# A change to a kernel

A Trainium2 kernel in Tile for eight cores. Each change is traced through the code before it is run; then its result is given, and at the end why.

## The inputs

From the reference program:

~~~python
kernel_name = 'mk_seq_postln_d2_jaxref_r4_bee1ac'
~~~

The reference program's inputs, by name, type and shape, before any split over the cores:

~~~text
L0_attn_x: bfloat16 [4, 1024, 512]
L0_attn_wq: bfloat16 [512, 512]
L0_attn_wk: bfloat16 [512, 512]
L0_attn_wv: bfloat16 [512, 512]
L0_attn_wo: bfloat16 [512, 512]
L0_attn_bo: bfloat16 [512]
L0_ffn_W1: bfloat16 [2048, 512]
L0_ffn_b1: bfloat16 [2048]
L0_ffn_W2: bfloat16 [512, 2048]
L0_ffn_b2: bfloat16 [512]
L1_attn_Wq: bfloat16 [512, 512]
L1_attn_bq: bfloat16 [512]
L1_attn_Wk: bfloat16 [512, 512]
L1_attn_bk: bfloat16 [512]
L1_attn_Wv: bfloat16 [512, 512]
L1_attn_bv: bfloat16 [512]
L1_attn_Wo: bfloat16 [512, 512]
L1_attn_bo: bfloat16 [512]
L1_ffn_W0: bfloat16 [2048, 512]
L1_ffn_bias0: bfloat16 [2048]
L1_ffn_W1: bfloat16 [512, 2048]
L1_ffn_bias1: bfloat16 [512]
~~~

## The kernel

This version passes the check below. Parts that the changes do not touch are left out, as marked.

~~~python
import math
import numpy as np
from concourse import mybir, bass
from concourse.libnrt import get_dma_mask_from_physical, PhysicalAddress, logical_to_physical_core_id
F32 = mybir.dt.float32
BF = mybir.dt.bfloat16
FP16 = mybir.dt.float16
ALU = mybir.AluOpType
AF = mybir.ActivationFunctionType
AX = mybir.AxisListType
GROUPS = [list(range(8))]
ALL8 = ("core_a", "core_b", "hbm")
def input_shard_spec():
    return {
        "L0_attn_x": (("core_a", "core_b"), None, None),
        "L0_attn_wq": (None, "hbm"),
        "L0_attn_wk": (None, "hbm"),
        "L0_attn_wv": (None, "hbm"),
        "L0_ffn_W1": (ALL8, None),
        "L0_ffn_W2": (None, ALL8),
        "L1_attn_Wq": (ALL8, None),
        "L1_attn_Wk": (ALL8, None),
# ... lines 23 to 27 left out
class Peers:
    def __init__(self, tc):
        self.tc = tc
    def arms(self):
        return self.tc.SwitchCoreId([mybir.EngineType.Pool], n=128)
    @staticmethod
    def target(arm, rank):
        d = logical_to_physical_core_id(
            arm.logical - arm.logical % 8 + rank, arm.node_id_4, trn_type="TRN2")
        mask = get_dma_mask_from_physical(int(arm) % 128, d)
        return PhysicalAddress.from_phys(d), mask
    @staticmethod
    def incoming(arm, ranks):
        n = 0
        base = arm.logical - arm.logical % 8
        for r in ranks:
            s = logical_to_physical_core_id(base + r, arm.node_id_4, trn_type="TRN2")
            d = logical_to_physical_core_id(arm.logical, arm.node_id_4, trn_type="TRN2")
            n += bin(get_dma_mask_from_physical(s, d)).count("1")
        return n
def kernel(tc, ins, outs):
    nc = tc.nc
    out = outs[0]
    pid = nc.partition_id()
    half = pid % 2
    PE, ACT, DVE, POOL, SP = nc.tensor, nc.scalar, nc.vector, nc.gpsimd, nc.sync
    SCALE = 1.0 / math.sqrt(32.0)
    MAGIC = 12582912.0
    peers = Peers(tc)
    decay = np.exp(-np.arange(1024, dtype=np.float64) / 1024.0)
    dk = decay.reshape(2, 2, 2, 128).transpose(1, 3, 0, 2).reshape(2, 128, 4)
    dec_dram = nc.inline_tensor(
        np.ascontiguousarray(np.concatenate([dk, 1e-6 / dk], axis=2).astype(np.float32)), name="decay_tab")
    eye = np.eye(128, dtype=np.float32)
    bf = mybir.dt.np(BF)
    eyeb_dram = nc.inline_tensor(eye.astype(bf), name="eyeb_tab")
    cm = np.where(np.arange(128)[:, None] <= np.arange(128)[None, :], 3.0e38, 0.0)
    cm_dram = nc.inline_tensor(np.ascontiguousarray(np.concatenate([cm, cm], axis=1)).astype(bf), name="cmask_tab")
    bm = np.zeros((128, 132), dtype=np.float32)
    for j in range(4):
        bm[j * 32:(j + 1) * 32, j * 32:(j + 1) * 32] = 1.0
        bm[j * 32:(j + 1) * 32, 128 + j] = 1.0
    f32_dram = nc.inline_tensor(np.ascontiguousarray(np.concatenate([eye, bm, bm], axis=1)), name="f32_tab")
    with tc.sbuf_pool(name="const", bufs=1) as cst, \
         tc.sbuf_pool(name="wts", bufs=1) as wp, \
         tc.psum_pool(name="ps", bufs=1) as pp, \
         tc.manual_schedule(engines={mybir.EngineType.PE, mybir.EngineType.Activation, mybir.EngineType.DVE}):
        at_cm = tc.sbuf_pool(name="attn", bufs=1)
        at = at_cm.__enter__()
        def psS(shape, dt, name):
            return pp.tile(shape, dt, tag="s", bufs=2, name=name)
        def psA(shape, dt, name):
            return pp.tile(shape, dt, tag="a", bufs=2, name=name)
        def psM(shape, dt, name):
            return pp.tile(shape, dt, tag="m", bufs=2, name=name)
        xin = at.tile([128, 8, 512], BF, name="xin")
        xd = ins["L0_attn_x"]
        def load_x(eng, t0, n):
            eng.dma_start(out=xin[:, t0:t0 + n, :],
                          in_=xd[0, t0 * 128:(t0 + n) * 128, :].rearrange("(t p) d -> p t d", p=128))
        wq = at.tile([128, 4, 256], BF, name="wq")
        wk = at.tile([128, 4, 256], BF, name="wk")
        wv = at.tile([128, 4, 256], BF, name="wv")
        w1n = at.tile([128, 2, 512], BF, name="w1n")
        w2n = at.tile([128, 4, 256], BF, name="w2n")
        qkn = wp.tile([128, 512], BF, name="qkn")
        von = wp.tile([128, 512], BF, name="von")
        f0n = wp.tile([128, 2, 512], BF, name="f0n")
        f1n = wp.tile([128, 4, 256], BF, name="f1n")
        identb = cst.tile([128, 128], BF, name="identb")
        cmask = cst.tile([128, 2, 128], BF, name="cmask")
        f32t = cst.tile([128, 392], F32, name="f32t")
        identf = f32t[:, 0:128]
        bmask = f32t[:, 128:392].rearrange("p (a b) -> p a b", a=2)
        def load_c(eng, tl, nm):
            eng.dma_start(out=tl[:], in_=ins[nm][:, :].rearrange("(c p) d -> p c d", p=128))
        load_x(SP, 0, 2)
        ACT.dma_start(out=identb[:], in_=eyeb_dram[:, :])
        load_x(ACT, 2, 2)
        load_c(SP, wk, "L0_attn_wk")
        load_c(ACT, wq, "L0_attn_wq")
        load_c(SP, w1n, "L0_ffn_W1")
        load_c(ACT, w2n, "L0_ffn_W2")
        load_c(SP, wv, "L0_attn_wv")
        SP.dma_start(out=f32t[:], in_=f32_dram[:, :])
        SP.dma_start(out=cmask[:].rearrange("p a b -> p (a b)"), in_=cm_dram[:, :])
        load_x(SP, 4, 2)
        load_x(SP, 6, 2)
        SP.dma_start(out=qkn[0:64, :], in_=ins["L1_attn_Wq"][:, :])
        SP.dma_start(out=qkn[64:128, :], in_=ins["L1_attn_Wk"][:, :])
        SP.dma_start(out=von[0:64, :], in_=ins["L1_attn_Wv"][:, :])
        SP.dma_start(out=von[64:128, :], in_=ins["L1_attn_Wo"][:, :])
        load_c(SP, f0n, "L1_ffn_W0")
        load_c(SP, f1n, "L1_ffn_W1")
        bst = cst.tile([36, 128], BF, name="bstage")
        SP.dma_start(out=bst[0:16, :], in_=ins["L0_ffn_b1"][:].rearrange("(c p) -> c p", p=128))
        SP.dma_start(out=bst[16:32, :], in_=ins["L1_ffn_bias0"][:].rearrange("(c p) -> c p", p=128))
        SP.dma_start(out=bst[32:36, :], in_=ins["L1_attn_bq"][:].rearrange("(c p) -> c p", p=128))
        wo = wp.tile([128, 4, 512], BF, name="wo")
        wod = ins["L0_attn_wo"]
        SP.dma_start(out=wo[:, 0:2, :], in_=wod[bass.ds(half * 256, 256), :].rearrange("(c p) d -> p c d", p=128))
        SP.dma_start(out=wo[:, 2:4, :], in_=wod[bass.ds(256 - half * 256, 256), :].rearrange("(c p) d -> p c d", p=128))
        xown = wp.tile([128, 4, 512], BF, name="xown")
        for q in range(2):
            SP.dma_start(out=xown[:, 2 * q:2 * q + 2, :],
                         in_=xd[0, bass.ds(half * 256 + q * 512, 256), :].rearrange("(t p) d -> p t d", p=128))
        brow = cst.tile([1, 5, 512], BF, name="brow")
        for i, nm in enumerate(("L0_attn_bo", "L1_attn_bk", "L1_attn_bv", "L1_attn_bo", "L1_ffn_bias1")):
            SP.dma_start(out=brow[:, i, :], in_=ins[nm][None, :])
        b2bc = cst.tile([128, 512], BF, name="b2bc")
        SP.dma_start(out=b2bc[:], in_=ins["L0_ffn_b2"][:].partition_broadcast(128))
        dtab = cst.tile([128, 8], F32, name="dtab")
        SP.dma_start(out=dtab[:], in_=dec_dram[bass.ds(half, 1), :, :].rearrange("o p c -> (o p) c"))
        ACT.preload_act_table_set("natural_log_exp_and_others")
        ones = cst.tile([128, 512], BF, name="ones")
        DVE.memset(ones[:], 1.0)
        onesf = cst.tile([128, 128], F32, name="onesf")
        DVE.memset(onesf[:], 1.0)
        epsc = cst.tile([128, 3], F32, name="epsc")
        DVE.memset(epsc[:, 0:1], 1e-5)
        DVE.memset(epsc[:, 1:2], MAGIC)
        DVE.memset(epsc[:, 2:3], -0.5)
        def warm(n):
            pw = psA([128, 512], F32, "warm")
            for _ in range(n):
                PE.matmul(pw[:], lhsT=ones[:, 0:128], rhs=ones[:], start=True, stop=True)
        warm(7)
        xT = at.tile([128, 4, 1024], BF, name="xT")
        QT = at.tile([128, 2, 1024], BF, name="QT")
        KT = at.tile([128, 2, 1024], BF, name="KT")
        V = at.tile([128, 8, 256], BF, name="V")
        def make_xT(t, eng):
            pt = psM([128, 4, 128], BF, "xtp")
            for c in range(4):
                PE.transpose(pt[:, c, :], xin[:, t, c * 128:(c + 1) * 128], identb[:])
            eng(xT[:, :, t * 128:(t + 1) * 128], pt[:])
        def proj_T(dst, w, g, hf, eng):
            ps = psM([128, 512], F32, "projT")
            for c in range(4):
                PE.matmul(ps[:], lhsT=w[:, c, g * 128:(g + 1) * 128],
                          rhs=xT[:, c, hf * 512:(hf + 1) * 512], start=(c == 0), stop=(c == 3))
            eng(dst[:, g, hf * 512:(hf + 1) * 512], ps[:])
        def proj_V(t0, eng):
            ps = psM([128, 2, 256], F32, "projV")
            for t in range(2):
                for c in range(4):
                    PE.matmul(ps[:, t, :], lhsT=xT[:, c, (t0 + t) * 128:(t0 + t + 1) * 128],
                              rhs=wv[:, c, :], start=(c == 0), stop=(c == 3))
            eng(V[:, t0:t0 + 2, :], ps[:])
        def gather(dst, src, stream):
            with tc.collective(replica_groups=GROUPS, stream=stream, shared_outs=[dst[:]], sems=1) as cc:
                inc = cc.remote_dma_broadcast_einops(dst[:], src[:], remote_sem=cc.sems[0], repeat="R p f -> S p R f")
                cc.wait_inc(cc.sems[0], inc, acquire=[dst[:]])
        am = cst.tile([128, 2], F32, name="am")
        amx = cst.tile([1, 2], F32, name="amx")
        amg = cst.tile([1, 8, 2], F32, name="amg")
        dl = cst.tile([1, 4], F32, name="dl")
        dlb = cst.tile([128, 4], F32, name="dlb")
        sh1 = wp.tile([128, 2048], BF, name="sh1")
        sh2 = wp.tile([128, 1024], BF, name="sh2")
        sh3 = wp.tile([128, 2048], BF, name="sh3")
        WF = wp.tile([128, 8, 2048], BF, name="WF")
        WA = wp.tile([128, 8, 1024], BF, name="WA")
        WG = wp.tile([128, 8, 2048], BF, name="WG")
        T = [at.tile([128, 1024], BF, name="T%d" % i) for i in range(2)]
        wflat = [w1n[:].rearrange("p a b -> p (a b)"), w2n[:].rearrange("p a b -> p (a b)")]
        cp = cst.tile([128, 4], F32, name="cp")
        cnts = cst.tile([1, 4], F32, name="cnts")
        cng = cst.tile([1, 8, 4], F32, name="cng")
        al = cst.tile([1, 4], F32, name="al")
        aln = cst.tile([1, 2, 2], F32, name="aln")
        alb = cst.tile([128, 4], F32, name="alb")
        bcolf = cst.tile([128, 36], F32, name="bcolf")
        def absmax(i):
            DVE.tensor_reduce(am[:, i:i + 1], wflat[i], axis=AX.X, op=ALU.max, apply_absolute_value=True)
        def absmax_send():
            pam = psM([1, 2, 128], F32, "pam")
            for i in range(2):
                PE.transpose(pam[:, i, :], am[:, i:i + 1], identf)
            DVE.tensor_reduce(amx[:], pam[:], axis=AX.X, op=ALU.max)
            gather(amg, amx, "amax")
        def thresholds():
            DVE.tensor_reduce(dl[:, 0:2], amg[:].rearrange("p r k -> p k r"), axis=AX.X, op=ALU.max)
            DVE.tensor_scalar(dl[:, 2:4], dl[:, 0:2], -0.05, None, op0=ALU.mult)
            DVE.tensor_scalar(dl[:, 0:2], dl[:, 0:2], 0.05, None, op0=ALU.mult)
            pdl = psM([128, 4], F32, "pdl")
            PE.matmul(pdl[:], lhsT=onesf[0:1, :], rhs=dl[:], start=True, stop=True)
            DVE.tensor_copy(dlb[:], pdl[:])
        def ternarize(i):
            A = at.tile([128, 1024], BF, name="mA")
            B = at.tile([128, 1024], BF, name="mB")
            DVE.tensor_scalar(A[:], wflat[i], dlb[:, i:i + 1], None, op0=ALU.is_gt)
            DVE.tensor_scalar(B[:], wflat[i], dlb[:, 2 + i:3 + i], None, op0=ALU.is_lt)
            DVE.tensor_tensor(T[i][:], A[:], B[:], op=ALU.subtract)
        def trans_block(dst_aps, src_aps, eng=None):
            pt = psM([128, len(src_aps), 128], BF, "wtp")
            for j, s in enumerate(src_aps):
                PE.transpose(pt[:, j, :], s, identb[:])
            (eng or DVE.tensor_copy)(dst_aps, pt[:])
        def wf1():
            trans_block(sh1[:, 0:1024].rearrange("p (c k) -> p c k", c=8),
                        [T[0][:, h * 512 + c * 128:h * 512 + (c + 1) * 128] for c in range(4) for h in range(2)])
        def wf2():
            trans_block(sh1[:, 1024:2048].rearrange("p (h k) -> p h k", h=8),
                        [T[1][:, o * 256 + h * 128:o * 256 + (h + 1) * 128] for h in range(2) for o in range(4)])
            gather(WF, sh1, "wf")
        s2 = sh2[:].rearrange("p (c m) -> p c m", c=4)
        def wa1():
            trans_block(s2[:, :, 0:128], [qkn[:, c * 128:(c + 1) * 128] for c in range(4)])
        def wa2():
            trans_block(s2[:, :, 128:256], [von[:, c * 128:(c + 1) * 128] for c in range(4)])
            gather(WA, sh2, "wa")
        def wg():
            trans_block(sh3[:, 0:1024].rearrange("p (c k) -> p c k", c=8),
                        [f0n[:, h, c * 128:(c + 1) * 128] for c in range(4) for h in range(2)], ACT.copy)
            trans_block(sh3[:, 1024:2048].rearrange("p (c k) -> p c k", c=8),
                        [f1n[:, o, h * 128:(h + 1) * 128] for h in range(2) for o in range(4)], ACT.copy)
            gather(WG, sh3, "wg")
        def count(i):
            P = at.tile([128, 1024], BF, name="mP")
            DVE.tensor_tensor_reduce(P[:], T[i][:], wflat[i], 1.0, 0.0, ALU.mult, ALU.add, cp[:, 2 * i:2 * i + 1])
            DVE.tensor_tensor_reduce(P[:], T[i][:], T[i][:], 1.0, 0.0, ALU.mult, ALU.add, cp[:, 2 * i + 1:2 * i + 2])
        def count_send():
            pc = psM([1, 4], F32, "pcnt")
            PE.matmul(pc[:], lhsT=onesf[:, 0:1], rhs=cp[:], start=True, stop=True)
            DVE.tensor_copy(cnts[:], pc[:])
            gather(cng, cnts, "cnt")
        def alphas():
            DVE.tensor_reduce(al[:], cng[:].rearrange("p r k -> p k r"), axis=AX.X, op=ALU.add)
            alv = al[:].rearrange("p (i k) -> p i k", k=2)
            DVE.tensor_scalar(aln[:, :, 1:2], alv[:, :, 1:2], 1.0, None, op0=ALU.max)
            DVE.reciprocal(aln[:, :, 1:2], aln[:, :, 1:2])
            DVE.tensor_tensor(aln[:, :, 0:1], alv[:, :, 0:1], aln[:, :, 1:2], op=ALU.mult)
            pal = psM([128, 4], F32, "pal")
            PE.matmul(pal[:], lhsT=onesf[0:1, :], rhs=aln[:].rearrange("p i k -> p (i k)"), start=True, stop=True)
            DVE.tensor_copy(alb[:], pal[:])
            pbc = psM([128, 36], BF, "pbc")
            PE.transpose(pbc[:], bst[:], identb[0:36, 0:36])
            DVE.tensor_copy(bcolf[:], pbc[:])
        x1 = wp.tile([128, 4, 512], FP16, name="x1")
        x1T = wp.tile([128, 4, 512], FP16, name="x1T")
        lnp = wp
        lnst = {}
        def ln_bn(src, k):
            st6 = lnp.tile([128, 6], F32, name="bst6", bufs=4)
            DVE.bn_stats(st6[:], src)
            mv = lnp.tile([128, 2], F32, name="bmv", bufs=4)
            DVE.bn_aggr(mv[:], st6[:])
            lnst[k] = [mv, lnp.tile([128, 1], F32, name="brs", bufs=4)]
        def ln_rs(k, how):
            mv, rs = lnst[k]
            if how == "lnexp":
                ACT.activation(rs[:], mv[:, 1:2], AF.Ln, bias=epsc[:, 0:1])
                ACT.activation(rs[:], rs[:], AF.Exp, scale=-0.5)
            elif how == "rsqrt":
                ACT.activation(rs[:], mv[:, 1:2], AF.Abs_reciprocal_sqrt, bias=epsc[:, 0:1])
            else:
                POOL.tensor_scalar(rs[:], mv[:, 1:2], 1e-5, None, op0=ALU.add)
                POOL.tensor_tensor(rs[:], rs[:], epsc[:, 2:3], op=ALU.pow)
        def ln_ap(dst, src, k):
            mv, rs = lnst[k]
            DVE.tensor_scalar(dst, src, mv[:, 0:1], rs[:], op0=ALU.subtract, op1=ALU.mult)
        def ln_all(dst, src, k, how):
            ln_bn(src, k)
            ln_rs(k, how)
            ln_ap(dst, src, k)
        def transp(dst, src, ident, dt, t, eng):
            pt = psM([128, 4, 128], dt, "trp")
            for c in range(4):
                PE.transpose(pt[:, c, :], src[:, c * 128:(c + 1) * 128], ident[:])
            eng(dst[:, :, t * 128:(t + 1) * 128], pt[:])
        identh = cst.tile([128, 128], FP16, name="identh")
        ctx = at.tile([128, 2, 2, 512], BF, name="ctx")
        cx = wp.tile([128, 2, 4, 256], BF, name="cx")
        def exchange_ctx(qh):
            with tc.collective(replica_groups=GROUPS, stream="ctx%d" % qh, shared_outs=[cx[:, qh, 2:4, :]], sems=1) as cc:
                for arm in peers.arms():
                    me = arm.logical % 8
                    pa, mask = peers.target(arm, me ^ 1)
                    cc.remote_dma(cx[:, qh, 2:4, :], ctx[:, qh, 1 - me % 2, :], remote_sem=cc.sems[0],
                                  pid=pa.pnc, routing_id=pa.rid, dma_engine_mask=mask)
                    cc.wait_inc(cc.sems[0], peers.incoming(arm, [me ^ 1]), acquire=[cx[:, qh, 2:4, :]])
            DVE.tensor_copy(cx[:, qh, 0:2, :].rearrange("p g w -> p (g w)"),
                            ctx[:, qh, bass.ds(half, 1), :].rearrange("p o w -> p (o w)"))
        wops = {}
        def wo_mm(t):
            q, w = t // 2, t % 2
            ps = wops[t] = psM([128, 512], F32, "wops")
            PE.matmul(ps[:], lhsT=ones[0:1, 0:128], rhs=brow[:, 0, :], start=True, stop=False)
            PE.matmul(ps[:], lhsT=identb[:], rhs=xown[:, t, :], start=False, stop=False)
            for c in range(4):
                PE.matmul(ps[:], lhsT=cx[:, q, c, w * 128:(w + 1) * 128], rhs=wo[:, c, :], start=False, stop=(c == 3))
        steps = [(qh, g, kb) for g in range(2) for qh in range(2) for kb in range(4 * qh + 4)]
        Pt = {}
        def scores(i, hp):
            qh, g, kb = steps[i]
            q0 = max(0, kb - 4 * qh) * 128
            st = psS([128, 2, 512], F32, "st")
            for hh in range(2):
                r = (hp * 2 + hh) * 32
                PE.matmul(st[:, hh, q0:512],
                          lhsT=KT[r:r + 32, g, kb * 128:(kb + 1) * 128],
                          rhs=QT[r:r + 32, g, qh * 512 + q0:(qh + 1) * 512],
                          start=True, stop=True, tile_position=(r, 0))
            P = at.tile([128, 2, 512], BF, name="P", bufs=6)
            ACT.activation(P[:, :, q0:512], st[:, :, q0:512], AF.Exp, scale=SCALE)
            Pt[i, hp] = P
        def causal(i):
            qh, g, kb = steps[i]
            if kb >= 4 * qh:
                q0 = (kb - 4 * qh) * 128
                for hp in range(2):
                    P = Pt[i, hp]
                    DVE.tensor_tensor(P[:, :, q0:q0 + 128], P[:, :, q0:q0 + 128], cmask[:], op=ALU.min)
        cur = {}
        def values(i):
            qh, g, kb = steps[i]
            q0 = max(0, kb - 4 * qh) * 128
            nkb = 4 * (qh + 1)
            if kb == 0:
                cur["acc"], cur["sm"] = psA([128, 512], F32, "acc"), psA([128, 512], F32, "sm")
            acc, sm = cur["acc"], cur["sm"]
            for h in range(4):
                PE.matmul(acc[h * 32:(h + 1) * 32, q0:512],
                          lhsT=V[:, kb, g * 128 + h * 32:g * 128 + (h + 1) * 32],
                          rhs=Pt[i, h // 2][:, h % 2, q0:512],
                          start=(kb == 0), stop=(kb == nkb - 1), tile_position=(0, h * 32))
            for h in range(4):
                PE.matmul(sm[h * 32:(h + 1) * 32, q0:512], lhsT=ones[:, 0:32],
                          rhs=Pt[i, h // 2][:, h % 2, q0:512],
                          start=(kb == 0), stop=(kb == nkb - 1), tile_position=(0, h * 32))
            if kb != nkb - 1:
                return None
            rec = at.tile([128, 512], F32, name="rec", bufs=2)
            ACT.activation(rec[:], sm[:], AF.Ln)
            ACT.activation(rec[:], rec[:], AF.Exp, scale=-1.0)
            src = acc
            if i + 1 < len(steps):
                src = at.tile([128, 512], F32, name="accS", bufs=2)
                DVE.tensor_copy(src[:], acc[:])
            def finish():
                cv = ctx[:, qh, :, :].rearrange("p a b -> p (a b)").rearrange("p (h g w) -> p h g w", h=2, g=2)
                DVE.tensor_tensor(cv[:, :, g, :], src[:].rearrange("p (h w) -> p h w", h=2),
                                  rec[:].rearrange("p (h w) -> p h w", h=2), op=ALU.mult)
            return finish
        dcopy, acopy = DVE.tensor_copy, ACT.copy
        def warmM(n):
            pw = psM([128, 512], F32, "warmM")
            for _ in range(n):
                PE.matmul(pw[:], lhsT=ones[:, 0:128], rhs=ones[:], start=True, stop=True)
        for t in range(4):
            make_xT(t, dcopy if t % 2 else acopy)
        proj_T(KT, wk, 0, 0, acopy)
        proj_T(QT, wq, 0, 0, acopy)
        absmax(0)
        absmax(1)
        fill = {
            0: [lambda: proj_V(0, dcopy)],
            1: [lambda: proj_V(2, dcopy), lambda: make_xT(4, dcopy)],
            2: [absmax_send, lambda: make_xT(5, dcopy), lambda: make_xT(6, dcopy), lambda: make_xT(7, dcopy),
                lambda: proj_T(QT, wq, 0, 1, dcopy)],
            4: [lambda: proj_T(KT, wk, 0, 1, dcopy)],
            5: [lambda: proj_V(4, dcopy)],
            6: [lambda: proj_V(6, dcopy), thresholds],
            7: [lambda: warmM(2), lambda: ternarize(0)],
            8: [lambda: proj_T(KT, wk, 1, 0, dcopy), lambda: ternarize(1)],
            9: [lambda: proj_T(QT, wq, 1, 0, dcopy)],
            10: [wf1, lambda: warmM(1)],
            11: [wf2, lambda: warmM(1)],
            12: [lambda: warmM(2), lambda: count(0)],
            13: [lambda: proj_T(QT, wq, 1, 1, dcopy)],
            14: [lambda: proj_T(KT, wk, 1, 1, dcopy), lambda: dcopy(identh[:], identb[:])],
            15: [lambda: warmM(2), lambda: count(1)],
            16: [lambda: warmM(2), count_send],
            17: [lambda: exchange_ctx(0), wa1, lambda: warmM(1)],
            18: [wa2, lambda: warmM(1)],
            19: [lambda: wo_mm(0), lambda: ln_bn(wops[0][:], 0)],
            20: [lambda: wo_mm(1), lambda: ln_bn(wops[1][:], 1), lambda: ln_rs(0, "lnexp")],
            21: [lambda: warmM(1), lambda: ln_ap(x1[:, 0, :], wops[0][:], 0), lambda: ln_rs(1, "lnexp")],
            22: [lambda: warmM(1), lambda: ln_ap(x1[:, 1, :], wops[1][:], 1),
                 lambda: transp(x1T, x1[:, 0, :], identh, FP16, 0, dcopy)],
            23: [lambda: transp(x1T, x1[:, 1, :], identh, FP16, 1, dcopy), lambda: warmM(1), alphas],
        }
        scores(0, 0)
        scores(0, 1)
        causal(0)
        fin_ = None
        for i in range(len(steps)):
            last = i + 1 == len(steps)
            if not last:
                scores(i + 1, 0)
            for f in fill.get(i, ()):
                f()
            if fin_:
                fin_()
            if not last:
                scores(i + 1, 1)
            fin_ = values(i)
            if not last:
                causal(i + 1)
        fin_()
        exchange_ctx(1)
        at_cm.__exit__(None, None, None)
        lt_cm = tc.sbuf_pool(name="late", bufs=1, reuse_waits="tile")
        wk_ = lt_cm.__enter__()
        def xr(name, dt):
            return wk_.tile([128, 4, 512], dt, name=name)
        def xt(name, dt):
            return wk_.tile([128, 4, 512], dt, name=name, tag="xt", bufs=2)
        WF1 = WF[:, :, 0:1024].rearrange("p r (c h) -> p r c h", c=4)
        WF2 = WF[:, :, 1024:2048].rearrange("p r (h o) -> p r h o", h=2)
        hT = wk_.tile([128, 16, 512], FP16, name="hT")
        def ffn1(xTt, W1v, bias0, scale, hf, r2):
            ps = psS([128, 4, 256], F32, "f1ps")
            for k in range(4):
                for c in range(4):
                    PE.matmul(ps[:, k, :], lhsT=W1v[:, r2 * 2 + k // 2, c, (k % 2) * 128:(k % 2 + 1) * 128],
                              rhs=xTt[:, c, hf * 256:(hf + 1) * 256], start=(c == 0), stop=(c == 3))
            for k in range(4):
                i = r2 * 4 + k
                ACT.activation(hT[:, i, hf * 256:(hf + 1) * 256], ps[:, k, :], AF.Gelu,
                               bias=bcolf[:, bias0 + i:bias0 + i + 1], scale=scale)
        ACT.preload_act_table(AF.Gelu)
        a1 = alb[:, 0:1]
        ffn1(x1T, WF1, 0, a1, 0, 0)
        wo_mm(2)
        ffn1(x1T, WF1, 0, a1, 0, 1)
# ... lines 455 to 464 left out
        y = wk_.tile([128, 4, 512], F32, name="y")
        ym = cst.tile([128, 4], F32, name="ym")
# ... lines 467 to 473 left out
        ym1 = cst.tile([128, 1], F32, name="ym1")
# ... lines 475 to 478 left out
        yx = cst.tile([1, 1], F32, name="yx")
        DVE.tensor_reduce(yx[:], pym[:], axis=AX.X, op=ALU.max)
        yg = cst.tile([1, 8, 1], F32, name="yg")
# ... lines 482 to 484 left out
        def z_x1(t):
            zps[t] = psA([128, 512], F32, "zps")
            PE.matmul(zps[t][:], lhsT=identh[:], rhs=x1[:, t, :], start=True, stop=False)
        def warmS(n):
            pw = psS([128, 512], F32, "warmS")
            for _ in range(n):
                PE.matmul(pw[:], lhsT=ones[:, 0:128], rhs=ones[:], start=True, stop=True)
# ... lines 492 to 497 left out
        ysb = cst.tile([128, 4], F32, name="ysb")
# ... lines 499 to 501 left out
        dhi = cst.tile([128, 128], BF, name="dhi")
        DVE.tensor_scalar(dhi[:], identf, ysb[:, 0:1], None, op0=ALU.mult)
        hib = cst.tile([128, 1], BF, name="hib")
        DVE.tensor_copy(hib[:], ysb[:, 0:1])
        DVE.tensor_tensor(ysb[:, 2:3], ysb[:, 0:1], hib[:], op=ALU.subtract)
        dlo = cst.tile([128, 128], BF, name="dlo")
# ... lines 508 to 510 left out
        Kr = wk_.tile([128, 4, 512], BF, name="Kr")
        Vr = wk_.tile([128, 4, 4, 132], BF, name="Vr")
        POOL.memset(Vr[:, :, :, 128:132], 1.0)
        qts = {}
        def q_act(t):
            yt = y[:, t, :]
            ACT.activation(yt, yt, AF.Identity, bias=epsc[:, 1:2], scale=ysb[:, 1:2])
        def q_dve(t):
            qt = qts[t] = wk_.tile([128, 512], BF, name="qt", bufs=4)
            DVE.tensor_scalar(qt[:], y[:, t, :], MAGIC, 7.0, op0=ALU.subtract, op1=ALU.min)
            DVE.tensor_scalar(qt[:], qt[:], -7.0, None, op0=ALU.max)
        def z_q(t):
            PE.matmul(zps[t][:], lhsT=dhi[:], rhs=qts[t][:], start=False, stop=False)
            PE.matmul(zps[t][:], lhsT=dlo[:], rhs=qts[t][:], start=False, stop=True)
        kvps = {}
        def kv(t, k):
            if k == 0:
                kvps[t] = psS([128, 2, 512], F32, "kvps")
            ps = kvps[t]
            b0, m0 = ((1, 64), (2, 128))[k]
            PE.matmul(ps[:, k, :], lhsT=ones[0:1, 0:128], rhs=brow[:, b0, :], start=True, stop=False)
            for c in range(4):
                PE.matmul(ps[:, k, :], lhsT=x2T[:, c, t * 128:(t + 1) * 128],
                          rhs=WAv[:, :, c, m0:m0 + 64], start=False, stop=(c == 3))
        def k_out(t):
            ACT.activation(Kr[:, t, :], kvps[t][:, 0, :], AF.Relu, scale=dtab[:, t:t + 1])
        def v_out(t):
            DVE.tensor_copy(Vr[:, t, :, 0:128], kvps[t][:, 1, :].rearrange("p (m k) -> p m k", m=4))
        def x2_T(t):
            transp(x2T, x2[:, t, :], identb, BF, t, acopy)
        def bn(t):
            ln_bn(zps[t][:], t)
            ln_rs(t, "rsqrt")
        def ap(t):
            ln_ap(x2[:, t, :], zps[t][:], t)
# ... lines 546 to 586 left out
        QTl = wk_.tile([128, 4, 512], BF, name="QTl")
        def q_proj(m):
            ps = psM([128, 512], F32, "qps")
            for c in range(4):
                for k in range(2):
                    PE.matmul(ps[k * 64:(k + 1) * 64, :], lhsT=WAv[:, 2 * m + k, c, 0:64], rhs=x2T[:, c, :],
                              start=(c == 0), stop=(c == 3), tile_position=(0, k * 64))
            ACT.activation(QTl[:, m, :], ps[:], AF.Relu, bias=bcolf[:, 32 + m:33 + m])
        q_proj(0)
        kvp = wk_.tile([128, 4, 132], F32, name="kvp")
# ... lines 597 to 604 left out
        kvr = wk_.tile([128, 4, 132], F32, name="kvr")
        with tc.collective(replica_groups=GROUPS, stream="kv", shared_outs=[kvr[:]], sems=1) as cc:
            for arm in peers.arms():
                me = arm.logical % 8
                pa, mask = peers.target(arm, me ^ 1)
                cc.remote_dma(kvr[:], kvp[:], remote_sem=cc.sems[0],
                              pid=pa.pnc, routing_id=pa.rid, dma_engine_mask=mask)
                cc.wait_inc(cc.sems[0], peers.incoming(arm, [me ^ 1]), acquire=[kvr[:]])
        for m in range(1, 4):
            q_proj(m)
        warmS(2)
        kvb = wk_.tile([128, 4, 132], BF, name="kvb")
# ... lines 617 to 620 left out
        for tp in range(2):
# ... lines 622 to 629 left out
            rd = wk_.tile([128, 2, 16, 1], F32, name="rd", bufs=2)
# ... lines 631 to 633 left out
            for tt in range(2):
                ao = wk_.tile([128, 16, 32], BF, name="ao", bufs=4)
# ... lines 636 to 639 left out
        def ao_T(t):
            transp(aoT, aos[t][:].rearrange("p h k -> p (h k)"), identb, BF, t, acopy)
        def lwo(t):
            po = pos[t] = psA([128, 512], F32, "lwo")
            PE.matmul(po[:], lhsT=ones[0:1, 0:128], rhs=brow[:, 3, :], start=True, stop=False)
            PE.matmul(po[:], lhsT=identb[:], rhs=x2[:, t, :], start=False, stop=False)
            for c in range(4):
                PE.matmul(po[:], lhsT=aoT[:, c, t * 128:(t + 1) * 128], rhs=WAv[:, :, c, 192:256], start=False, stop=(c == 3))
        def bn3(t, how):
            ln_bn(pos[t][:], t)
            ln_rs(t, how)
        def ap3(t):
            ln_ap(x3[:, t, :], pos[t][:], t)
# ... lines 653 to 685 left out
        for t in range(4):
            ps = psA([128, 512], F32, "g2ps")
            PE.matmul(ps[:], lhsT=ones[0:1, 0:128], rhs=brow[:, 4, :], start=True, stop=False)
            PE.matmul(ps[:], lhsT=identh[:], rhs=x3[:, t, :], start=False, stop=False)
            for i in range(16):
                PE.matmul(ps[:], lhsT=hT[:, i, t * 128:(t + 1) * 128], rhs=WG2[:, i // 2, i % 2, :],
                          start=False, stop=(i == 15))
            ln_all(x4[:, t, :], ps[:], t, "rsqrt")
            ft = fw[:, t, :].rearrange("p (r d) -> p r d", r=8)
            r0 = (t // 2) * 512 + (t % 2) * 128
            with tc.collective(replica_groups=GROUPS, stream="out%d" % t, shared_outs=[fw[:, t, :]], sems=1) as cc:
                for arm in tc.SwitchCoreId([mybir.EngineType.Pool, mybir.EngineType.SP], n=128):
                    me = arm.logical % 8
                    if me:
                        pa, mask = peers.target(arm, 0)
                        cc.remote_dma(ft[:, me, :], x4[:, t, :], remote_sem=cc.sems[0],
                                      pid=pa.pnc, routing_id=pa.rid, dma_engine_mask=mask)
                    else:
                        SP.dma_start(out=out[0, r0:r0 + 128, :], in_=x4[:, t, :])
                        cc.wait_entry_barrier(synchronizes=[fw[:, t, :]])
                        cc.wait_inc(cc.sems[0], peers.incoming(arm, range(1, 8)), acquire=[fw[:, t, :]])
                        SP.dma_start(out=out[1:4, r0:r0 + 128, :].rearrange("b w d -> w b d"), in_=ft[:, 2:8:2, :])
                        SP.dma_start(out=out[0:4, r0 + 256:r0 + 384, :].rearrange("b w d -> w b d"), in_=ft[:, 1:8:2, :])
        lt_cm.__exit__(None, None, None)
~~~

## The check

Each version is built for the chip and then run in the instruction-level simulator with its race detector on. The run must end, and the outputs must be finite and agree with the reference within bounds. A version can fail by a data race, a semaphore race, a deadlock, NaN or inf, wrong values, a read of memory that it has not written, or a refusal by the build. The simulator fills memory that was never written with NaN and refuses most reads of bytes that still belong to an earlier tile. Tile gives a tile its slot at its first write; tiles of one tag take their slots in the order in which the code first writes them, while other ready work may be reordered; a deadlock over slots is found when the kernel is built.

## Change 1, to the kernel above

~~~diff
--- before.py
+++ after.py
@@ -62,7 +62,7 @@
     bf = mybir.dt.np(BF)
     eyeb_dram = nc.inline_tensor(eye.astype(bf), name="eyeb_tab")
     cm = np.where(np.arange(128)[:, None] <= np.arange(128)[None, :], 3.0e38, 0.0)
-    cm_dram = nc.inline_tensor(np.ascontiguousarray(np.concatenate([cm, cm], axis=1)).astype(bf), name="cmask_tab")
+    cm_dram = nc.inline_tensor(cm.astype(bf), name="cmask_tab")
     bm = np.zeros((128, 132), dtype=np.float32)
     for j in range(4):
         bm[j * 32:(j + 1) * 32, j * 32:(j + 1) * 32] = 1.0
@@ -70,16 +70,19 @@
     f32_dram = nc.inline_tensor(np.ascontiguousarray(np.concatenate([eye, bm, bm], axis=1)), name="f32_tab")
     with tc.sbuf_pool(name="const", bufs=1) as cst, \
          tc.sbuf_pool(name="wts", bufs=1) as wp, \
-         tc.psum_pool(name="ps", bufs=1) as pp, \
          tc.manual_schedule(engines={mybir.EngineType.PE, mybir.EngineType.Activation, mybir.EngineType.DVE}):
         at_cm = tc.sbuf_pool(name="attn", bufs=1)
         at = at_cm.__enter__()
+        pool = {}
+        ps_cm = tc.psum_pool(name="ps1", bufs=1)
+        pool["p"] = ps_cm.__enter__()
+        bufs = {"s": 3, "a": 1, "m": 1}
         def psS(shape, dt, name):
-            return pp.tile(shape, dt, tag="s", bufs=2, name=name)
+            return pool["p"].tile(shape, dt, tag="s", bufs=bufs["s"], name=name)
         def psA(shape, dt, name):
-            return pp.tile(shape, dt, tag="a", bufs=2, name=name)
+            return pool["p"].tile(shape, dt, tag="a", bufs=bufs["a"], name=name)
         def psM(shape, dt, name):
-            return pp.tile(shape, dt, tag="m", bufs=2, name=name)
+            return pool["p"].tile(shape, dt, tag="m", bufs=bufs["m"], name=name)
         xin = at.tile([128, 8, 512], BF, name="xin")
         xd = ins["L0_attn_x"]
         def load_x(eng, t0, n):
@@ -95,7 +98,7 @@
         f0n = wp.tile([128, 2, 512], BF, name="f0n")
         f1n = wp.tile([128, 4, 256], BF, name="f1n")
         identb = cst.tile([128, 128], BF, name="identb")
-        cmask = cst.tile([128, 2, 128], BF, name="cmask")
+        cmask = cst.tile([128, 128], BF, name="cmask")
         f32t = cst.tile([128, 392], F32, name="f32t")
         identf = f32t[:, 0:128]
         bmask = f32t[:, 128:392].rearrange("p (a b) -> p a b", a=2)
@@ -103,14 +106,14 @@
             eng.dma_start(out=tl[:], in_=ins[nm][:, :].rearrange("(c p) d -> p c d", p=128))
         load_x(SP, 0, 2)
         ACT.dma_start(out=identb[:], in_=eyeb_dram[:, :])
-        load_x(ACT, 2, 2)
-        load_c(SP, wk, "L0_attn_wk")
-        load_c(ACT, wq, "L0_attn_wq")
-        load_c(SP, w1n, "L0_ffn_W1")
+        load_c(ACT, wk, "L0_attn_wk")
+        load_c(SP, wq, "L0_attn_wq")
+        load_c(ACT, w1n, "L0_ffn_W1")
+        load_x(SP, 2, 2)
         load_c(ACT, w2n, "L0_ffn_W2")
         load_c(SP, wv, "L0_attn_wv")
+        SP.dma_start(out=cmask[:], in_=cm_dram[:, :])
         SP.dma_start(out=f32t[:], in_=f32_dram[:, :])
-        SP.dma_start(out=cmask[:].rearrange("p a b -> p (a b)"), in_=cm_dram[:, :])
         load_x(SP, 4, 2)
         load_x(SP, 6, 2)
         SP.dma_start(out=qkn[0:64, :], in_=ins["L1_attn_Wq"][:, :])
@@ -141,6 +144,8 @@
         ACT.preload_act_table_set("natural_log_exp_and_others")
         ones = cst.tile([128, 512], BF, name="ones")
         DVE.memset(ones[:], 1.0)
+        zeros = cst.tile([1, 32], BF, name="zeros")
+        DVE.memset(zeros[:], 0.0)
         onesf = cst.tile([128, 128], F32, name="onesf")
         DVE.memset(onesf[:], 1.0)
         epsc = cst.tile([128, 3], F32, name="epsc")
@@ -153,27 +158,28 @@
                 PE.matmul(pw[:], lhsT=ones[:, 0:128], rhs=ones[:], start=True, stop=True)
         warm(7)
         xT = at.tile([128, 4, 1024], BF, name="xT")
-        QT = at.tile([128, 2, 1024], BF, name="QT")
-        KT = at.tile([128, 2, 1024], BF, name="KT")
+        KQ = at.tile([128, 2, 2, 1024], BF, name="KQ")
         V = at.tile([128, 8, 256], BF, name="V")
-        def make_xT(t, eng):
-            pt = psM([128, 4, 128], BF, "xtp")
-            for c in range(4):
-                PE.transpose(pt[:, c, :], xin[:, t, c * 128:(c + 1) * 128], identb[:])
-            eng(xT[:, :, t * 128:(t + 1) * 128], pt[:])
-        def proj_T(dst, w, g, hf, eng):
-            ps = psM([128, 512], F32, "projT")
-            for c in range(4):
-                PE.matmul(ps[:], lhsT=w[:, c, g * 128:(g + 1) * 128],
-                          rhs=xT[:, c, hf * 512:(hf + 1) * 512], start=(c == 0), stop=(c == 3))
-            eng(dst[:, g, hf * 512:(hf + 1) * 512], ps[:])
-        def proj_V(t0, eng):
+        def make_xT(ch, eng):
+            pt = psM([128, 4, 2, 128], BF, "xtp")
+            for t in range(2):
+                for c in range(4):
+                    PE.transpose(pt[:, c, t, :], xin[:, 2 * ch + t, c * 128:(c + 1) * 128], identb[:])
+            eng(xT[:, :, ch * 256:(ch + 1) * 256], pt[:].rearrange("p c t w -> p c (t w)"))
+        def proj_KQ(g, ch, eng):
+            ps = psM([128, 2, 256], F32, "projT")
+            for k, w in ((0, wk), (1, wq)):
+                for c in range(4):
+                    PE.matmul(ps[:, k, :], lhsT=w[:, c, g * 128:(g + 1) * 128],
+                              rhs=xT[:, c, ch * 256:(ch + 1) * 256], start=(c == 0), stop=(c == 3))
+            eng(KQ[:, g, :, ch * 256:(ch + 1) * 256], ps[:])
+        def proj_V(ch, eng):
             ps = psM([128, 2, 256], F32, "projV")
             for t in range(2):
                 for c in range(4):
-                    PE.matmul(ps[:, t, :], lhsT=xT[:, c, (t0 + t) * 128:(t0 + t + 1) * 128],
+                    PE.matmul(ps[:, t, :], lhsT=xT[:, c, (2 * ch + t) * 128:(2 * ch + t + 1) * 128],
                               rhs=wv[:, c, :], start=(c == 0), stop=(c == 3))
-            eng(V[:, t0:t0 + 2, :], ps[:])
+            eng(V[:, 2 * ch:2 * ch + 2, :], ps[:])
         def gather(dst, src, stream):
             with tc.collective(replica_groups=GROUPS, stream=stream, shared_outs=[dst[:]], sems=1) as cc:
                 inc = cc.remote_dma_broadcast_einops(dst[:], src[:], remote_sem=cc.sems[0], repeat="R p f -> S p R f")
@@ -297,18 +303,18 @@
                 PE.transpose(pt[:, c, :], src[:, c * 128:(c + 1) * 128], ident[:])
             eng(dst[:, :, t * 128:(t + 1) * 128], pt[:])
         identh = cst.tile([128, 128], FP16, name="identh")
-        ctx = at.tile([128, 2, 2, 512], BF, name="ctx")
+        ctx = at.tile([128, 4, 2, 256], BF, name="ctx")
         cx = wp.tile([128, 2, 4, 256], BF, name="cx")
         def exchange_ctx(qh):
             with tc.collective(replica_groups=GROUPS, stream="ctx%d" % qh, shared_outs=[cx[:, qh, 2:4, :]], sems=1) as cc:
                 for arm in peers.arms():
                     me = arm.logical % 8
                     pa, mask = peers.target(arm, me ^ 1)
-                    cc.remote_dma(cx[:, qh, 2:4, :], ctx[:, qh, 1 - me % 2, :], remote_sem=cc.sems[0],
+                    cc.remote_dma(cx[:, qh, 2:4, :], ctx[:, 2 * qh + 1 - me % 2, :, :], remote_sem=cc.sems[0],
                                   pid=pa.pnc, routing_id=pa.rid, dma_engine_mask=mask)
                     cc.wait_inc(cc.sems[0], peers.incoming(arm, [me ^ 1]), acquire=[cx[:, qh, 2:4, :]])
             DVE.tensor_copy(cx[:, qh, 0:2, :].rearrange("p g w -> p (g w)"),
-                            ctx[:, qh, bass.ds(half, 1), :].rearrange("p o w -> p (o w)"))
+                            ctx[:, bass.ds(half + 2 * qh, 1), :, :].rearrange("p o g w -> p (o g w)"))
         wops = {}
         def wo_mm(t):
             q, w = t // 2, t % 2
@@ -317,117 +323,126 @@
             PE.matmul(ps[:], lhsT=identb[:], rhs=xown[:, t, :], start=False, stop=False)
             for c in range(4):
                 PE.matmul(ps[:], lhsT=cx[:, q, c, w * 128:(w + 1) * 128], rhs=wo[:, c, :], start=False, stop=(c == 3))
-        steps = [(qh, g, kb) for g in range(2) for qh in range(2) for kb in range(4 * qh + 4)]
+        def wo_out(t):
+            z = at.tile([128, 512], F32, name="zS", bufs=2)
+            DVE.tensor_copy(z[:], wops[t][:])
+            wops[t] = z
+            ln_bn(z[:], t)
+        steps = [(g, qc, kp) for g in range(2) for qc in range(4) for kp in range(qc + 1)]
         Pt = {}
-        def scores(i, hp):
-            qh, g, kb = steps[i]
-            q0 = max(0, kb - 4 * qh) * 128
-            st = psS([128, 2, 512], F32, "st")
-            for hh in range(2):
-                r = (hp * 2 + hh) * 32
-                PE.matmul(st[:, hh, q0:512],
-                          lhsT=KT[r:r + 32, g, kb * 128:(kb + 1) * 128],
-                          rhs=QT[r:r + 32, g, qh * 512 + q0:(qh + 1) * 512],
-                          start=True, stop=True, tile_position=(r, 0))
-            P = at.tile([128, 2, 512], BF, name="P", bufs=6)
-            ACT.activation(P[:, :, q0:512], st[:, :, q0:512], AF.Exp, scale=SCALE)
-            Pt[i, hp] = P
+        def scores(i):
+            g, qc, kp = steps[i]
+            diag = kp == qc
+            wid = 384 if diag else 512
+            for hp in range(2):
+                st = psS([128, 2, 512], F32, "st")
+                for k in range(2):
+                    off = 128 if diag and k else 0
+                    for hh in range(2):
+                        r = (hp * 2 + hh) * 32
+                        PE.matmul(st[:, hh, k * 256:k * 256 + 256 - off],
+                                  lhsT=KQ[r:r + 32, g, 0, (2 * kp + k) * 128:(2 * kp + k + 1) * 128],
+                                  rhs=KQ[r:r + 32, g, 1, qc * 256 + off:(qc + 1) * 256],
+                                  start=True, stop=True, tile_position=(r, 0))
+                P = at.tile([128, 2, 512], BF, name="P", bufs=6)
+                ACT.activation(P[:, :, 0:wid], st[:, :, 0:wid], AF.Exp, scale=SCALE)
+                Pt[i, hp] = P
         def causal(i):
-            qh, g, kb = steps[i]
-            if kb >= 4 * qh:
-                q0 = (kb - 4 * qh) * 128
+            g, qc, kp = steps[i]
+            if kp == qc:
                 for hp in range(2):
-                    P = Pt[i, hp]
-                    DVE.tensor_tensor(P[:, :, q0:q0 + 128], P[:, :, q0:q0 + 128], cmask[:], op=ALU.min)
+                    Pv = Pt[i, hp][:].rearrange("p h (k w) -> p h k w", k=2)[:, :, :, 0:128]
+                    DVE.tensor_tensor(Pv, Pv, cmask[:, None, None, :].to_broadcast([128, 2, 2, 128]), op=ALU.min)
         cur = {}
         def values(i):
-            qh, g, kb = steps[i]
-            q0 = max(0, kb - 4 * qh) * 128
-            nkb = 4 * (qh + 1)
-            if kb == 0:
-                cur["acc"], cur["sm"] = psA([128, 512], F32, "acc"), psA([128, 512], F32, "sm")
-            acc, sm = cur["acc"], cur["sm"]
-            for h in range(4):
-                PE.matmul(acc[h * 32:(h + 1) * 32, q0:512],
-                          lhsT=V[:, kb, g * 128 + h * 32:g * 128 + (h + 1) * 32],
-                          rhs=Pt[i, h // 2][:, h % 2, q0:512],
-                          start=(kb == 0), stop=(kb == nkb - 1), tile_position=(0, h * 32))
-            for h in range(4):
-                PE.matmul(sm[h * 32:(h + 1) * 32, q0:512], lhsT=ones[:, 0:32],
-                          rhs=Pt[i, h // 2][:, h % 2, q0:512],
-                          start=(kb == 0), stop=(kb == nkb - 1), tile_position=(0, h * 32))
-            if kb != nkb - 1:
+            g, qc, kp = steps[i]
+            diag = kp == qc
+            if kp == 0:
+                cur["acc"] = psA([128, 2, 256], F32, "acc")
+                for h in range(4):
+                    PE.matmul(cur["acc"][h * 32:(h + 1) * 32].rearrange("p a b -> p (a b)"), lhsT=zeros[0:1, :],
+                              rhs=ones[0:1, :], start=True, stop=False, tile_position=(0, h * 32))
+            acc = cur["acc"]
+            for w in range(2):
+                for k in range(2):
+                    off = 128 if diag and k else 0
+                    for h in range(4):
+                        PE.matmul(acc[h * 32:(h + 1) * 32, w, off:256],
+                                  lhsT=ones[:, 0:32] if w else V[:, 2 * kp + k, g * 128 + h * 32:g * 128 + (h + 1) * 32],
+                                  rhs=Pt[i, h // 2][:, h % 2, k * 256:k * 256 + 256 - off],
+                                  start=False, stop=(diag and k == 1 and w == 1), tile_position=(0, h * 32))
+            if not diag:
                 return None
-            rec = at.tile([128, 512], F32, name="rec", bufs=2)
-            ACT.activation(rec[:], sm[:], AF.Ln)
-            ACT.activation(rec[:], rec[:], AF.Exp, scale=-1.0)
             src = acc
             if i + 1 < len(steps):
-                src = at.tile([128, 512], F32, name="accS", bufs=2)
+                src = at.tile([128, 2, 256], F32, name="accS", bufs=2)
                 DVE.tensor_copy(src[:], acc[:])
+            rec = at.tile([128, 256], F32, name="rec", bufs=2)
+            ACT.activation(rec[:], src[:, 1, :], AF.Ln)
+            ACT.activation(rec[:], rec[:], AF.Exp, scale=-1.0)
             def finish():
-                cv = ctx[:, qh, :, :].rearrange("p a b -> p (a b)").rearrange("p (h g w) -> p h g w", h=2, g=2)
-                DVE.tensor_tensor(cv[:, :, g, :], src[:].rearrange("p (h w) -> p h w", h=2),
-                                  rec[:].rearrange("p (h w) -> p h w", h=2), op=ALU.mult)
+                DVE.tensor_tensor(ctx[:, qc, g, :], src[:, 0, :], rec[:], op=ALU.mult)
             return finish
         dcopy, acopy = DVE.tensor_copy, ACT.copy
         def warmM(n):
             pw = psM([128, 512], F32, "warmM")
             for _ in range(n):
                 PE.matmul(pw[:], lhsT=ones[:, 0:128], rhs=ones[:], start=True, stop=True)
-        for t in range(4):
-            make_xT(t, dcopy if t % 2 else acopy)
-        proj_T(KT, wk, 0, 0, acopy)
-        proj_T(QT, wq, 0, 0, acopy)
-        absmax(0)
-        absmax(1)
+        pre = {
+            0: [lambda: proj_V(0, dcopy), lambda: make_xT(1, acopy), lambda: proj_KQ(0, 1, dcopy)],
+            2: [lambda: make_xT(2, dcopy), lambda: proj_KQ(0, 2, dcopy)],
+            5: [lambda: proj_KQ(0, 3, dcopy)],
+        }
         fill = {
-            0: [lambda: proj_V(0, dcopy)],
-            1: [lambda: proj_V(2, dcopy), lambda: make_xT(4, dcopy)],
-            2: [absmax_send, lambda: make_xT(5, dcopy), lambda: make_xT(6, dcopy), lambda: make_xT(7, dcopy),
-                lambda: proj_T(QT, wq, 0, 1, dcopy)],
-            4: [lambda: proj_T(KT, wk, 0, 1, dcopy)],
-            5: [lambda: proj_V(4, dcopy)],
-            6: [lambda: proj_V(6, dcopy), thresholds],
-            7: [lambda: warmM(2), lambda: ternarize(0)],
-            8: [lambda: proj_T(KT, wk, 1, 0, dcopy), lambda: ternarize(1)],
-            9: [lambda: proj_T(QT, wq, 1, 0, dcopy)],
-            10: [wf1, lambda: warmM(1)],
-            11: [wf2, lambda: warmM(1)],
-            12: [lambda: warmM(2), lambda: count(0)],
-            13: [lambda: proj_T(QT, wq, 1, 1, dcopy)],
-            14: [lambda: proj_T(KT, wk, 1, 1, dcopy), lambda: dcopy(identh[:], identb[:])],
-            15: [lambda: warmM(2), lambda: count(1)],
-            16: [lambda: warmM(2), count_send],
-            17: [lambda: exchange_ctx(0), wa1, lambda: warmM(1)],
-            18: [wa2, lambda: warmM(1)],
-            19: [lambda: wo_mm(0), lambda: ln_bn(wops[0][:], 0)],
-            20: [lambda: wo_mm(1), lambda: ln_bn(wops[1][:], 1), lambda: ln_rs(0, "lnexp")],
-            21: [lambda: warmM(1), lambda: ln_ap(x1[:, 0, :], wops[0][:], 0), lambda: ln_rs(1, "lnexp")],
-            22: [lambda: warmM(1), lambda: ln_ap(x1[:, 1, :], wops[1][:], 1),
-                 lambda: transp(x1T, x1[:, 0, :], identh, FP16, 0, dcopy)],
-            23: [lambda: transp(x1T, x1[:, 1, :], identh, FP16, 1, dcopy), lambda: warmM(1), alphas],
+            0: [lambda: absmax(0)],
+            1: [lambda: proj_V(1, dcopy), lambda: absmax(1)],
+            2: [absmax_send],
+            3: [lambda: proj_V(2, dcopy)],
+            4: [lambda: make_xT(3, dcopy), thresholds],
+            5: [lambda: ternarize(0)],
+            6: [lambda: proj_V(3, dcopy), lambda: ternarize(1)],
+            7: [wf1, lambda: warmM(1)],
+            8: [wf2, lambda: warmM(1)],
+            90: [lambda: proj_KQ(1, 0, dcopy)],
+            9: [lambda: proj_KQ(1, 1, dcopy)], 10: [lambda: count(0)],
+            11: [lambda: proj_KQ(1, 2, dcopy), lambda: count(1)], 12: [count_send],
+            13: [lambda: dcopy(identh[:], identb[:]), lambda: warmM(1)],
+            14: [lambda: exchange_ctx(0), lambda: proj_KQ(1, 3, dcopy)],
+            15: [wa1, lambda: warmM(1)],
+            16: [wa2, lambda: warmM(1)],
+            17: [lambda: wo_mm(0), lambda: wo_out(0)],
+            18: [lambda: ln_rs(0, "lnexp"), lambda: wo_mm(1), lambda: wo_out(1), lambda: ln_ap(x1[:, 0, :], wops[0][:], 0)],
+            19: [lambda: ln_rs(1, "lnexp"), lambda: transp(x1T, x1[:, 0, :], identh, FP16, 0, dcopy),
+                 lambda: ln_ap(x1[:, 1, :], wops[1][:], 1)],
         }
-        scores(0, 0)
-        scores(0, 1)
+        pre[9] = fill.pop(90)
+        make_xT(0, acopy)
+        proj_KQ(0, 0, acopy)
+        scores(0)
         causal(0)
         fin_ = None
         for i in range(len(steps)):
             last = i + 1 == len(steps)
+            for f in pre.get(i, ()):
+                f()
             if not last:
-                scores(i + 1, 0)
+                scores(i + 1)
             for f in fill.get(i, ()):
                 f()
             if fin_:
                 fin_()
-            if not last:
-                scores(i + 1, 1)
             fin_ = values(i)
             if not last:
                 causal(i + 1)
         fin_()
         exchange_ctx(1)
+        transp(x1T, x1[:, 1, :], identh, FP16, 1, dcopy)
+        alphas()
         at_cm.__exit__(None, None, None)
+        ps_cm.__exit__(None, None, None)
+        ps_cm = tc.psum_pool(name="ps2", bufs=1, reuse_waits="tile")
+        pool["p"] = ps_cm.__enter__()
+        bufs.update({"s": 2, "a": 2, "m": 2})
         lt_cm = tc.sbuf_pool(name="late", bufs=1, reuse_waits="tile")
         wk_ = lt_cm.__enter__()
         def xr(name, dt):
@@ -707,3 +722,4 @@
                         SP.dma_start(out=out[1:4, r0:r0 + 128, :].rearrange("b w d -> w b d"), in_=ft[:, 2:8:2, :])
                         SP.dma_start(out=out[0:4, r0 + 256:r0 + 384, :].rearrange("b w d -> w b d"), in_=ft[:, 1:8:2, :])
         lt_cm.__exit__(None, None, None)
+        ps_cm.__exit__(None, None, None)
~~~

### Trace

1. The diff, in order.
 - `cm_dram` becomes [128,128].
 - Pool `pp` (tags s/a/m, 2 bufs each) becomes `ps1` with bufs 3/1/1; `ps2` with 2/2/2 opens later with `reuse_waits="tile"`.
 - `cmask` shrinks. The x, wk, wq and w1n loads move between the SP and ACT queues.
 - `zeros` [1,32] is new.
 - `QT`/`KT` merge into `KQ` [128,2,2,1024]. `make_xT`, `proj_KQ` and `proj_V` work on 256-token chunks.
 - `ctx` becomes [128,4,2,256], and `exchange_ctx` is re-indexed.
 - `wo_out` with `zS` is new.
 - `steps`, `scores`, `causal` and `values` become 20 steps of 256 queries × 256 keys, with numerators and sums in one `acc` bank.
 - The `pre`/`fill` tables are rewritten. A transposition of x1 and `alphas` follow the loop. The pools close and reopen.

2. PSUM space. `st` is 2×512×4 = 4096 bytes, two banks, so three slots take 6 banks. `acc` is 2×256×4 = 2048 bytes, one bank. The widest m tile, `xtp`, is 4×2×128×2 = 2048 bytes, one bank. The sum is 8 banks exactly. `ps2` takes 4+2+2 = 8.

3. SBUF growth. `KQ` is 8192 bytes against 4096+4096. `rec` falls from 2×2048 to 2×1024, `accS` stays, `zS` adds 2×2048, `cmask` loses 256 and `zeros` adds at most 64. The net is about +1.9 KiB. Printed const is roughly 12 KiB, wts 116 KiB and attn 74 KiB, about 202 KiB against 208 usable, so the early phase fits by the printed lines. The late pool's sizes are unchanged.

4. Do producers precede readers? `steps`: g0 qc0 is 0; qc1 is 1-2; qc2 is 3-5; qc3 is 6-9; g1 repeats at 10-19.
 - Step 0: `make_xT(0)` and `proj_KQ(0,0)` precede `scores(0)`. `pre[0]` writes V blocks 0-1 and KQ chunk 1 before `scores(1)`=(0,1,0), so both are ready.
 - Step 2: `pre[2]` writes chunk 2 before `scores(3)`=(0,2,0); `values(2)` needs V chunk 1, from `fill[1]`.
 - Step 5: `make_xT(3)` ran in `fill[4]`, `pre[5]` writes chunk 3 before `scores(6)`; V chunk 2 came in `fill[3]`. V chunk 3 comes in `fill[6]`, needed first at step 9.
 - Second half: `pre[9]` writes (1,0) before `scores(10)`, `fill[9]` (1,1) before `scores(11)`, `fill[11]` (1,2) before `scores(13)`, `fill[14]` (1,3) before `scores(16)`.

5. Scores layout. On the diagonal, k=0 fills columns 0:256 and k=1 columns 256:384. Exp reads 0:384, `values` reads 0:256 and 256:384, and the mask touches 0:128 and 256:384. Nothing reads 384:512. The `Pv` view has h stride 512, k stride 256, w 128: three free dims, within a `tensor_tensor` pattern. Both masked blocks are the triangular ones, key ≤ query, so one [128,128] mask with zero steps serves all four.

6. Do row tiles meet in a bank? For a pair, hh=0 always uses row tile r and bank `st[:,0]`, hh=1 row tile r+32 and bank `st[:,1]`; k only changes columns. The second `start=True` clears written bits of the bank, not data, as the Trainium skill's PSUM page states, and it overwrites its own columns. A slot changes row tile only after its exp has read it.

7. Is `acc` sound with two sums in one bank? A plain `start=True` per half would clear the other half's bits. The new code instead issues, per h, a K=1 matmul of `zeros` with `ones[0:1,:]` over all 512 columns of quadrant h, `start=True`. All later ones have `start=False` and find bits set, so they add: w=0 gets V·P, w=1 the row sums. Step 0: kp=0 diagonal, k=0 covers 0:256, k=1 128:256. Step 9, the fourth kp, adds on. The four column tiles own disjoint quadrants.

8. The stop flag lands only on w=1, columns 128:256. Does the w=0 half stay open for its reader? The PSUM page says that on hardware `last_mm` has no observable effect and a synchronised mid-group read is allowed; it does not say whether the simulator allows one. The DVE copy reads after the tracked matmuls.

9. One slot for `acc`: can it deadlock? At step 2 `DVE.tensor_copy(src[:], acc[:])` is the only reader; `rec` reads `src`. The copy precedes the zeroing matmuls of step 3 in the code, so PE waits on an earlier DVE instruction. At step 19 `src = acc`; Ln and then `finish` read it, the latter after `rec`, so ACT and DVE are ordered on that bank.

10. One slot for tag m. It is enough that each m tile that is read is drained by an instruction written before the next one. `wops` was the long-lived one: its `ln_ap` came steps later. `wo_out` does `DVE.tensor_copy(z[:], wops[t][:])` and sets `wops[t] = z`, so the bank is free before `wo_mm(1)`. Two `zS` bufs hold t=0 and t=1. pam, pdl, wtp, pcnt, trp, pal and pbc are each read by the next DVE line. `make_xT(1, acopy)` drains on ACT after exp(0) and before exp(1). Every wait points backwards in code order.

11. Other slots. `P` has 6 bufs and at most 4 live; `st` has 3, each freed by its exp. `accS` and `rec` are read by the next step's `fin_`, with two bufs.

12. Exchange timing. `exchange_ctx(0)` at fill 14 needs qc 0 and 1 for both g. The last, (g1, qc1), is made at step 12 and its `finish` runs in step 13 before `values(13)`. Sent is `ctx[:, 2*qh+1-me%2]`, kept is `half+2*qh`: tokens (2q+half)·256, matching `xown`. Shapes are [128,2,256] on both sides. `exchange_ctx(1)` follows the final `fin_()`.

13. Quantities from collectives. `amg` is sent at 2 and read at 4; `dlb` precedes `ternarize` at 5 and 6; T precedes wf1 and wf2 at 7 and 8; counts at 10 and 11 precede `count_send` at 12, and `alphas` follows the loop. `identh` is written at 13 and first used at 19. `ln_ap` for t=1 at 19 precedes its transposition. Operand loads that changed queue still write the same tiles.

14. Pool switch. `at_cm` leaves before `ps_cm`, entered after it; one lies in SBUF and the other in PSUM. No ps1 tile is named after the exit: `wops[0]` and `wops[1]` are replaced and last read at 18 and 19. `reuse_waits="tile"` is given to the new PSUM pool, so its first writes wait for old readers. Whether `psum_pool` takes this argument is not printed. Lines 455 to 464 are left out.

15. Weighing: no fault was found on the paths traced. The riskiest new access is the accumulation of two halves in one `acc` bank, closed by the zeroing matmul with `start=True` over all 512 columns and `start=False` afterwards. Residual risk lies in the builder's view of the pool reopening. The forecast is that the version passes.

Verdict before the run: it passes the check (chance of passing: 82 in 100).

### Result

The version passed the check.

## Why change 1 passed

A near version read memory that it had not written, or went out of bounds:

~~~text
concourse.bass_interp.WorkerFailure: Worker process crashed during simulation: 1 (exit code 1), 2 (exit code 1), 3 (exit code 1), 4 (exit code 1), 5 (exit code 1), 6 (exit code 1), 7 (exit code 1), 8 (exit code 1)
Worker 1 raised RuntimeError: Attempt to read data for sbuf tensor KQ_186 (id: 30) accessed memory that's uninitialized
(The other workers' errors are in this exception's `raised`, and on stderr.)
~~~

From that version to this one:

~~~diff
--- before.py
+++ after.py
@@ -404,8 +404,7 @@
             7: [wf1, lambda: warmM(1)],
             8: [wf2, lambda: warmM(1)],
-            9: [lambda: proj_KQ(1, 0, dcopy)],
-            10: [lambda: proj_KQ(1, 1, dcopy), lambda: count(0)],
-            11: [lambda: warmM(1), lambda: count(1)],
-            12: [lambda: proj_KQ(1, 2, dcopy), count_send],
+            90: [lambda: proj_KQ(1, 0, dcopy)],
+            9: [lambda: proj_KQ(1, 1, dcopy)], 10: [lambda: count(0)],
+            11: [lambda: proj_KQ(1, 2, dcopy), lambda: count(1)], 12: [count_send],
             13: [lambda: dcopy(identh[:], identb[:]), lambda: warmM(1)],
             14: [lambda: exchange_ctx(0), lambda: proj_KQ(1, 3, dcopy)],
@@ -417,5 +416,5 @@
                  lambda: ln_ap(x1[:, 1, :], wops[1][:], 1)],
         }
-        pre[9] = fill.pop(9)
+        pre[9] = fill.pop(90)
         make_xT(0, acopy)
         proj_KQ(0, 0, acopy)
~~~

The easiest break is the order in which `KQ` is filled and read. In the loop, `scores(i + 1)` stands after `pre[i]` but before `fill[i]`, so a projection that `scores(i + 1)` reads must sit in `pre[i]`, in an earlier `pre` or fill, or before the loop.

Steps 10, 11 and 13 open (g1, qc0), (g1, qc1) and (g1, qc2). The passing table puts `proj_KQ(1, 0)` in `pre[9]`, `proj_KQ(1, 1)` in `fill[9]` (before `scores(11)` at i=10) and `proj_KQ(1, 2)` in `fill[11]` (before `scores(13)` at i=12). The spare key 90 lets `pre[9] = fill.pop(90)` take the first while key 9 keeps the second.

The near version had `proj_KQ(1, 1)` in `fill[10]` and `proj_KQ(1, 2)` in `fill[12]`, each just after the scores that read it. Its run stopped with "KQ_186 ... accessed memory that's uninitialized". The message names no instruction; the reader is likely `scores(11)` at i=10, the first late one. `scores(13)` would have been the next (not run).

The order of reads and writes comes from the loop. Tile takes a read's dependences from the accesses issued before it, so it cannot make the read wait for a write that the code issues later; the message reports the unwritten read.

On a chip. No chip run of this version is shown, and a pass in the simulator leaves that open.

The trace in hindsight. Step 4 decided it: it places (1,0), (1,1), (1,2) and (1,3) before `scores(10)`, `scores(11)`, `scores(13)` and `scores(16)`; the near version broke that order for (1,1) and (1,2). Step 15 named the `acc` bank as the riskiest access, though the near run failed on `KQ`.

Step 3 is false in one figure, "about +1.9 KiB": zS +4096, rec −2048, cmask −256, zeros +64 gives 1856 bytes, 1.81 KiB. The fit is unaffected.

Step 14 left open whether `psum_pool` takes `reuse_waits`; the pass settles that the builder accepts it. Lines 455 to 464 and the late pool stayed unread there; the pass shows no fault met in them.

To carry over. When projections move between tables run before and after the next step's scores, list for each chunk the iteration that writes it and the iteration that first issues its read, and check which table comes first within one iteration.
